# A change to a kernel

A Trainium2 kernel in raw Bass. Each change is traced through the code before it is run; then its result is given, and at the end why.

## The inputs

The reference program's inputs, by name, type and shape:

~~~text
L0_attn_x: float32 [4, 1024, 512]
L0_attn_norm1_w: float32 [512]
L0_attn_wq: float32 [512, 256]
L0_attn_wk: float32 [512, 256]
L0_attn_wv: float32 [512, 512]
L0_attn_w_ig: float32 [512, 8]
L0_attn_b_ig: float32 [8]
L0_attn_w_fg: float32 [512, 8]
L0_attn_b_fg: float32 [8]
L0_attn_w_og: float32 [512, 512]
L0_attn_mh_w: float32 [512]
L0_attn_w_out: float32 [512, 512]
L0_attn_norm2_w: float32 [512]
L0_attn_w_gate: float32 [512, 2048]
L0_attn_w_up: float32 [512, 2048]
L0_attn_w_down: float32 [2048, 512]
L0_ffn_lut: float32 [16]
L0_ffn_gate_idx: int32 [1376, 512]
L0_ffn_up_idx: int32 [1376, 512]
L0_ffn_down_idx: int32 [512, 1376]
~~~

## The kernel

This version passes the check below. Parts that the changes do not touch are left out, as marked.

~~~python
import concourse.bass as bass
from concourse import mybir
from contextlib import ExitStack
import numpy as np
P = 128
D = 512
KT = D // P
H = 8
DQ = 32
DV = 64
VS = DV + 1
G = 2
HG = H // G
BATCH, SEQ = 4, 1024
TOK = 512
NB = TOK // P
HALVES = SEQ // TOK
FF, INTER, LUT = 2048, 1376, 16
NF = -(-INTER // P)
NFP = 12
NM = FF // P
# ... lines 22 to 79 left out
    def __init__(self, sem, per_pass, names, credit=0, ahead=0):
        self.sem, self.per_pass, self.names, self.credit, self.ahead = sem, per_pass, names, credit, ahead
# ... lines 82 to 84 left out
        b, half = at
# ... lines 86 to 93 left out
    def __init__(self, sem, per_pass, names, early, credit=0):
# ... lines 95 to 103 left out
class Tiles:
    def __init__(self, sems, per_pass, done):
        self.gate = Steps(sems["pe_gate"], per_pass, ["done"], credit=done)
        self.up = Steps(sems["pe_up"], per_pass, ["done"], credit=2 + done)
        self.down = Steps(sems["pe_down"], per_pass, ["done"], credit=2 + done)
        self.tanh = Steps(sems["act_tanh"], per_pass, ["done"], credit=done)
        self.hid = Steps(sems["act_hid"], per_pass, ["hi"], credit=done)
        self.gated = Steps(sems["vec_gate"], per_pass, ["done"], credit=1 + done)
        self.hm = Steps(sems["vec_hm"], per_pass, ["done"], credit=1 + done)
        self.low = Steps(sems["pool_hid"], per_pass, ["lo"], credit=1 + done)
def program(nc, x, w_attn, w_gates, norm1, b_gates, mh_w, norm2, w_mlp, lut, idx, out):
# ... lines 115 to 117 left out
    with ctx:
        def sb(name, shape, dt=f32):
            return ctx.enter_context(nc.sbuf_tensor(name, shape, dt))
        def sem(name):
            return ctx.enter_context(nc.semaphore(name))
# ... lines 123 to 130 left out
        WQ = [sb(f"qk_w_{s}", [P, KT, D], f32r) for s in ("hi", "lo")]
        with nc.sbuf_tensor("look_w", [P, 16, D], f32) as look_w:
# ... lines 133 to 135 left out
        WVO = [sb(f"vo_w_{s}", [P, 2, KT, D], f32r) for s in ("hi", "lo")]
        WO = [sb(f"out_w_{s}", [P, KT, D], f32r) for s in ("hi", "lo")]
# ... lines 138 to 142 left out
        with nc.sbuf_tensor("first_rows", [P, 12, D], f32) as first_rows:
            pass
        W3 = sb("gud", [P, 2, 3, 2, D], f32r)
        XN = [sb(f"xn_{i}", [P, NB, D]) for i in range(2)]
        XH = [[sb(f"act{i}_{s}", [P, KT, TOK], f32r) for s in ("hi", "lo")] for i in range(2)]
        th = sb("th", [P, TOK])
        hm = sb("hm", [P, TOK])
# ... lines 150 to 155 stand in the diff
        va = sb("va", [P, NB * H * VS + P - VS])
        qbd = sb("qbd", [P, HG, P])
        ar = sb("ar", [P, HG, P])
# ... lines 159 to 173 left out
        tf = sb("tf", [P, NB, H])
        ef = sb("ef", [P, NB, H])
        st6 = sb("st6", [P, NB, 6])
# ... lines 177 to 182 stand in the diff
        rh = sb("rh", [P, H])
        ident = sb("ident", [P, P])
        maskd = sb("maskd", [P, P])
# ... lines 186 to 195 left out
        def og(half):
            return XN[1 - half]
        def rows(at):
            o = first_rows[:, 8:12, :] if here(at, SECOND) else XN[1 - at[1]]
# ... lines 200 to 217 left out
        xn_first = first_rows[:, 0:NB, :]
        ar2, ex2, ct2, qbd2 = [first_rows[:, NB + i, :].rearrange("p (h n) -> p h n", h=HG) for i in range(4)]
        rest = [look_w[:, i * NB:(i + 1) * NB, :] for i in range(4)]
# ... lines 221 to 226 left out
        ACC = [ctx.enter_context(nc.psum_tensor(f"acc{i}", [P, D], f32)) for i in range(NB)]
        GB = ctx.enter_context(nc.psum_tensor("gate_bank", [P, TOK], f32))
        UB = ctx.enter_context(nc.psum_tensor("up_bank", [P, TOK], f32))
# ... lines 230 to 235 left out
        ld_dn = [sem(f"ld_dn{i}") for i in range(2)]
# ... lines 237 to 270 left out
        vec_w = sem("vec_w")
# ... lines 272 to 290 left out
        act_qkT = Steps(sem("act_qkT"), NB, ["part", "done"])
        act_v = Steps(sem("act_v"), NB, ["done"])
        act_o = Steps(sem("act_o"), NB, ["done"])
# ... lines 294 to 299 stand in the diff
        vec_o = Steps(sem("vec_o"), NB, ["done"])
        vec_qkT = Steps(sem("vec_qkT"), NB, ["lo"], credit=-NB)
        vec_unit = Steps(sem("vec_unit"), UNITS, ["weights", "before", "heads", "update", "state"])
        vec_norm = Steps(sem("vec_norm"), NB, ["size", "floor", "inverse", "divided", "squares", "sums", "mean", "scaled", "gated"])
        vec_hoT = Steps(sem("vec_hoT"), NB, ["lo"])
        vec_x1 = Steps(sem("vec_x1"), NB, ["x1", "stats", "mv", "ms", "ms2"])
# ... lines 306 to 316 stand in the diff
        pool_norm = Steps(sem("pool_norm"), NB, ["root"])
        pool_x1 = Steps(sem("pool_x1"), NB, ["root"])
        pool_ln = Steps(sem("pool_ln"), 1, ["root", "root1"], ahead=1)
        vec_rest = Steps(sem("vec_rest"), 2 * NB, ["done"], credit=1 - BATCH * HALVES * 2 * NB)
# ... lines 321 to 331 left out
        GHO = Tiles(tile_sems, NF, BATCH * HALVES * (NM - NF))
        POOL_CONSTS = 9
        IDENT_DONE = 3
        FIRST, SECOND, TAIL = (0, 0), (0, 1), (BATCH, 0)
        def here(at, place):
            return isinstance(at[0], int) and at == place
        def previous(at):
            return at[0], at[1] - 1
# ... lines 340 to 375 left out
        def raw_part(m):
            return raw_mlp[:, (0, 2, 1, 3)[m % 4], 0:3 * D].rearrange("p (g n) -> p g n", g=3)
        def pick(at, u, even, odd):
            return odd if here(at, FIRST) and u % 2 else even
        def xt_bank(at, i):
            return ACC[2 + i % 2] if here(at, FIRST) else (B, A, GB, UB)[i]
        def ho_bank(at, i):
            return B if not here(at, FIRST) else UB if i < NB - 1 else GB
        def pj_bank(at, n):
            return ACC[2 + n % 2] if here(at, SECOND) and n < 2 * NB else AB[n % 2]
        def chunk_stored(e, at, i):
            e.wait_ge(st_qk[i], at[0] * (HALVES * 32) + (at[1] * 32 + 32))
# ... lines 388 to 392 left out
        def stack_loaded(at, u):
            return at[0] * (HALVES * NB * 96) + ((at[1] - 1) * NB + u // 2 + 1) * 96
        def max_loaded(at, j):
            return at[0] * (HALVES * NB * 8) + (at[1] * NB // 2 + j // 2 + 1) * 16
        def raw_w(kind, k):
            return XN[1][:, k, :] if kind == 1 else raw_gu[:, k // 2, (k % 2) * D:(k % 2 + 1) * D]
        def w_part(s, kind):
            return WQ[s] if kind == 0 else WVO[s][:, kind - 1, :, :] if kind < 3 else WO[s]
        def loads(of, at, t):
            b, half = at
            if of is MLP:
                return b * (NM * 16) + ((half * NM + t) // 2 + 1) * 16
            done = BATCH * HALVES * (NM - NF) // 2
            return b * (NF * 16) + (done + (half * NF + t) // 2 + 1) * 16
        def slot(of, at, t):
            return (at[1] * (NM if of is MLP else NF) + t) % 2
        PRE = (0, -1)
        def tiles_left(e, steps, at):
            if not here(at, FIRST):
                e.wait_ge(steps.sem, steps.before(previous(at)))
        def wait(e, steps, at, k, name="done"):
            e.wait_ge(steps.sem, steps.of(at, k, name))
        block = ctx.enter_context(nc.Block())
        @block.sync
        def _(sp):
            sp.sem_inc(ld_x[0], 16)
            sp.sem_inc(st_w, 16)
            for i in range(NB):
                sp.sem_inc(st_qk[i], 32)
            for z in range(2):
                sp.sem_inc(st_out[z], 16)
                sp.sem_inc(ld_gu[z], 16 * NM // 2)
                sp.sem_inc(ld_dn[z], 16 * NM // 2)
            for i in (2, 3):
                sp.dma_start(XN[0][:, i, :], x[i * P:(i + 1) * P, :]).then_inc(ld_first[i], 16)
# ... lines 428 to 602 left out
            sp.dma_start(ghost_parts[NF - 1, pad:P, 4 * D:6 * D], va[pad:P, 0:2 * D]).then_inc(st_pad, 16)
            sp.wait_ge(ld_vo[0], 32 + 32 * HALVES * (BATCH - 1))
            sp.wait_ge(ld_vo[1], 32 * HALVES * (BATCH - 1))
            sp.wait_ge(st_xt, 32 * (BATCH * HALVES - 1))
            sp.wait_ge(st_x1, 16 * BATCH * HALVES)
            blocks = [(BATCH + n // HALVES, n % HALVES) for n in range(BATCH * HALVES)]
            for n, at in enumerate(blocks):
                half = at[1]
                for t in range(NF):
# ... lines 612 to 618 left out
                    if t in (1, 2) and n + 1 < len(blocks):
                        if t == 1 and n:
                            wait(sp, GHO.up, blocks[n - 1], NF - 1)
# ... lines 622 to 624 left out
                    if t == 3:
                        if n:
                            wait(sp, vec_out, blocks[n - 1], NB - 1)
                            sp.dma_start(rows_of(out, (n - 1) * TOK), rest[1 - half]).then_inc(st_out[1 - half], 16)
                        else:
                            wait(sp, vec_out, (BATCH, -1), NB - 1)
                            sp.dma_start(rows_of(mlp_rows, (BATCH * HALVES - 1) * TOK), XN[0][:]).then_inc(st_mlp[0], 16)
                    if t == 4:
                        sp.wait_ge(st_out[half], 16 * (n // 2 + 1))
                        sp.dma_start(rest[half], rows_of(x, n * TOK)).then_inc(ld_rest[0], 16)
                    if t == 5:
                        sp.wait_ge(vec_rest.sem, vec_rest.before(at))
                        sp.dma_start(rest[2], rows_of(x1_rows, n * TOK)).then_inc(ld_rest[1], 16)
                    if t == 6:
# ... lines 639 to 641 left out
                        sp.dma_start(rest[3], rows_of(mlp_rows, n * TOK)).then_inc(ld_rest[2], 16)
            last = blocks[-1]
            for i in range(NB):
                first = (BATCH * HALVES - 1) * TOK + i * P
                wait(sp, vec_out, last, i)
                sp.dma_start(out[first:first + P, :], rest[last[1]][:, i, :]).then_inc(st_out[last[1]], 16)
# ... lines 648 to 650 left out
        def _(pe):
            pe.sem_inc(pe_unit.sem, 1)
            pe.sem_inc(MLP.up.sem, 2)
            pe.sem_inc(MLP.down.sem, 2)
# ... lines 655 to 663 left out
            def toks(i):
                return slice(i * P, (i + 1) * P)
            def proj(at, n, begin=0, end=3 * KT):
                kind, i = n // NB, n % NB
                if begin:
# ... lines 669 to 675 stand in the diff
                    pass
                elif n < 2:
                    wait(pe, vec_xT, previous(at), NB - 2 + n, "lo")
                elif n < NB + 2:
                    wait(pe, act_qk, at, n - 2, "k")
                elif n < 2 * NB + 2:
                    wait(pe, act_v, at, n - 2 - NB)
                else:
# ... lines 684 to 689 stand in the diff
                    mm.then_inc((pe_qk, pe_v, pe_o)[kind].sem, 1)
            def transposes(dst, srcs, stage):
                for k, s in enumerate(srcs):
                    mm = pe.transpose(dst[:, k * P:(k + 1) * P], s, ident[:])
                mm.then_inc(stage.sem, 1)
            def q_k_T(at, i):
                wait(pe, act_qk, at, i, "k")
                if i:
                    wait(pe, act_qkT, at, i - 1, "done")
                    if not here(at, FIRST):
                        wait(pe, vec_qkT, at, i - 1, "lo")
# ... lines 701 to 704 left out
            def unit_1(at, u):
# ... lines 706 to 719 left out
                if u % 2 and u >= 3:
                    wait(pe, vec_hoT, at, u // 2 - 1, "lo")
# ... lines 722 to 743 left out
            def ho_T(at, i):
# ... lines 745 to 749 left out
                elif i < NB - 1:
                    wait(pe, vec_hoT, at, i - 1, "lo")
                else:
                    wait(pe, act_qkT, SECOND, NB - 1, "done")
                    wait(pe, vec_qkT, SECOND, NB - 1, "lo")
                f = hn[:, :, :].rearrange("p h d -> p (h d)")
                transposes(ho_bank(at, i), [f[:, k * P:(k + 1) * P] for k in range(KT)], pe_hoT)
            def out_proj(at, i):
                wait(pe, vec_hoT, at, NB - 1, "lo")
# ... lines 759 to 767 left out
                split((ACC[i] if here(at, FIRST) else AB[i % 2])[:], [pair(XH[at[1]], S_, k, toks(i)) for k in range(KT)],
                      [pair(WO, S_, k, S_) for k in range(KT)]).then_inc(pe_out.sem, 1)
            def h2_T(at, i):
# ... lines 771 to 774 left out
                    wait(pe, vec_x1, at, i + 2, "x1")
                else:
                    wait(pe, vec_h2S, at, i - 2, "scaled")
# ... lines 778 to 784 stand in the diff
                    if i >= 2:
                        wait(pe, vec_xT, at, i - 2, "lo")
                elif i < 2:
                    wait(pe, vec_h2S, at, i + 2, "scaled")
                else:
                    wait(pe, MLP.gated if i == 2 else MLP.hm, previous(at), NM - 1)
                transposes(xt_bank(at, i), [src[:, i, k * P:(k + 1) * P] for k in range(KT)], pe_xT)
            def gate(of, at, t, act, stage=None):
                z = slot(of, at, t)
                if of is MLP and here(at, FIRST):
                    pe.wait_ge(mlp_lo[0], t + 1)
                else:
                    pe.wait_ge(ld_gu[z], loads(of, at, t))
                if t == 0 and stage:
                    wait(pe, act_qkT, stage, NB - 1, "done")
                    wait(pe, vec_qkT, stage, NB - 1, "lo")
                else:
                    wait(pe, of.gated, at, t - 1)
                if t == 0:
                    if of is MLP:
                        wait(pe, vec_h2T, at, NB - 1, "lo")
                        if not stage:
                            wait(pe, vec_xT, at, NB - 1, "lo")
                    elif here(at, TAIL):
                        wait(pe, vec_xT, previous(at), NB - 1, "lo")
                    else:
                        n = (at[0] - BATCH) * HALVES + at[1]
                        pe.wait_ge(ld_xt[n % 2], 32 * ((n + 1) // 2))
                    pe.sem_inc(pe_passed, 1)
                split(GB[:], [(W3[:, z, 0, 0, toks(k)], W3[:, z, 0, 1, toks(k)]) for k in range(KT)],
                      [pair(act, S_, k, S_) for k in range(KT)]).then_inc(of.gate.sem, 1)
            def up(of, at, t, act, stage=None):
                z = slot(of, at, t)
                if t == 0 and stage:
                    wait(pe, vec_rows, stage, 0, "factors")
                else:
# ... lines 821 to 826 stand in the diff
                    pe.wait_ge(vec_out.sem, vec_out.before(at))
                    if here(at, FIRST):
                        wait(pe, vec_h2S, at, NB - 1, "scaled")
                if of is MLP and here(at, FIRST):
                    pe.wait_ge(mlp_lo[1], t + 1)
                else:
                    pe.wait_ge(ld_dn[z], loads(of, at, t))
                wait(pe, of.hid, at, t, "hi")
                for i in range(NB):
                    for n in range(2):
                        pe.matmul(ACC[i][:], HH[0][:, toks(i)], W3[:, z, 2, n, :], start=t == 0 and n == 0, stop=False)
                wait(pe, of.low, at, t, "lo")
                for i in range(NB):
                    mm = pe.matmul(ACC[i][:], HH[1][:, toks(i)], W3[:, z, 2, 0, :], start=False, stop=t == last)
                mm.then_inc(of.down.sem, 1)
# ... lines 842 to 853 stand in the diff
                wait(pe, act_gates, at, 0, "logits")
                pe.sem_inc(pe_passed, 1)
                for i in range(NB):
                    mm = pe.transpose(UB[:, i * 4 * H:(i + 1) * 4 * H], gts(at)[:, toks(i)], ident[0:4 * H, 0:4 * H])
                mm.then_inc(pe_gates.sem, 1)
            def gate_rows(at):
                wait(pe, act_gates, at, 0, "log")
                if here(at, SECOND):
                    wait(pe, vec_hoT, FIRST, NB - 2, "lo")
                pe.sem_inc(pe_passed, 1)
                for i in range(NB):
                    mm = pe.transpose(UB[0:40, toks(i)], gt[:, i, :], ident[:])
                mm.then_inc(pe_gates.sem, 1)
            def factors(at):
                wait(pe, act_gates, at, 0, "exps")
                wait(pe, vec_rows, at, 0, "a")
                pe.sem_inc(pe_passed, 1)
# ... lines 871 to 978 left out
            for b in range(1, BATCH):
                for half in range(HALVES):
# ... lines 981 to 984 left out
            for n in range(BATCH * HALVES):
                at = (BATCH + n // HALVES, n % HALVES)
                for t in range(NF):
                    gate(GHO, at, t, XH[at[1]])
                    up(GHO, at, t, XH[at[1]])
# ... lines 990 to 996 stand in the diff
                wait(act, pe_xT, at, i)
                if not here(at, PRE) and not here(at, FIRST):
                    wait(act, MLP.up, previous(at), NM - 1)
                act.activation(XH[1 - at[1] % 2][0][:, :, i * P:(i + 1) * P], xt_bank(at, i)[:].rearrange("p (k n) -> p k n", k=KT),
                               ACT.Copy).then_inc(act_xT.sem, 1)
            def tanh(of, at, t, stage=None):
# ... lines 1003 to 1005 left out
                act.wait_ge(of.hm.sem, of.hm.of(at, t, "done") - 1)
                act.activation(th[:], GB[:], ACT.Tanh, scale=0.5).then_inc(of.tanh.sem, 1)
            def hid(of, at, t):
# ... lines 1009 to 1014 stand in the diff
                act.wait_ge(ld_const, 16 * 4)
                act.wait_ge(ld_wg, 16)
                for k in range(KT):
                    act.activation(WG[:, k, 0, :], raw_dn[:, k * 2 * H:(k + 1) * 2 * H], ACT.Copy, scale=n1[:, k:k + 1])\
                        .then_inc(act_w, 1)
            def weights_hi(kind):
                for k in range(KT):
                    if kind == 1:
                        act.wait_ge(ld_wv[k // 2], 16)
                    else:
                        act.wait_ge(ld_wr[k // 2], (16, 0, 32, 48)[kind])
                    if kind < 3:
                        act.activation(w_part(0, kind)[:, k, :], raw_w(kind, k), ACT.Copy, scale=n1[:, k:k + 1]).then_inc(act_w, 1)
                    else:
                        act.activation(w_part(0, kind)[:, k, :], raw_w(kind, k), ACT.Copy).then_inc(act_w, 1)
            def mlp_hi_(m, part):
                z = m % 2
                act.wait_ge(ld_mlp[m % 4], 16 * (m // 4 + 1))
                if m >= 2:
                    act.wait_ge((st_gu, st_dn)[part][z], 16 * (m // 2))
                    wait(act, (MLP.up, MLP.down)[part], FIRST, m - 2)
                kinds = slice(2, 3) if part else slice(0, 2)
                act.activation(W3[:, z, kinds, 0, :], raw_part(m)[:, kinds, :], ACT.Copy).then_inc(mlp_hi[part], 1)
# ... lines 1038 to 1047 left out
            def look_step(at, n, what):
# ... lines 1049 to 1070 left out
                else:
# ... lines 1072 to 1075 left out
                    ins = act.activation(level_of(n, what), bit0(), ACT.Identity, bias=lt[:, 2 * what:2 * what + 1],
                                         scale=ld[:, what:what + 1])
                ins.then_inc(look_act, 1)
                if what == "z" and n + 1 < (LEFT if here(at, TAIL) else PER_PAIR):
                    if n:
                        act.wait_ge(look_act, in_act(at, n - 1, "m3"))
                        act.wait_ge(look_b0, count(at, PER_PAIR, n))
                        act.sem_inc(act_passed, 1)
                    load_idx(at, n + 1)
            def upper(at, n):
                act.wait_ge(look_vec, in_vec(at, n, STEPS_V))
                if n > span_of(look_kind(at))[0]:
                    pair_stored(act, at, n - 1)
                act.activation(pair[:, 0, :].bitcast(f32r), level_of(n, 2), ACT.Copy).then_inc(ghost_hi, 1)
# ... lines 1090 to 1098 stand in the diff
                wait(act, pe_gates, at, 0, "logits")
                if here(at, SECOND):
                    wait(act, vec_o, FIRST, NB - 1)
                act.activation(gts(at)[:, :], UB[0:4 * H, :], ACT.Copy).then_inc(act_gates.sem, 1)
            def gate_logs(at):
                wait(act, vec_rows, at, 0, "biased")
                act.activation(gt[:, :, 0:H], gn2[:, :, 0:H], ACT.Tanh, scale=1 / CAP).then_inc(act_gates.sem, 1)
                act.activation(tf[:, :, :], gn2[:, :, H:], ACT.Tanh, scale=1 / CAP).then_inc(act_gates.sem, 1)
                wait(act, act_gates, at, 0, "tanh_f")
                act.activation(ef[:, :, :], tf[:, :, :], ACT.Exp, scale=-CAP).then_inc(act_gates.sem, 1)
                wait(act, act_gates, at, 0, "exp")
                act.activation(gt[:, :, 32:40], ef[:, :, :], ACT.Ln, bias=1.0).then_inc(act_gates.sem, 1)
            def gate_rows(at):
                wait(act, pe_gates, at, 0, "rows")
                if here(at, FIRST):
                    act.wait_ge(vec_w, 3 * KT)
# ... lines 1115 to 1118 left out
                act.activation(rows(at)[1], UB[32:40, :], ACT.Copy).then_inc(act_gates.sem, 1)
            def exps(at):
# ... lines 1121 to 1123 left out
                act.activation(rwe[96:96 + H, :], rows(at)[2], ACT.Copy).then_inc(act_gates.sem, 1)
# ... lines 1125 to 1128 left out
            def load_max(at, j):
                if j == 0:
                    act.wait_ge(st_max, at[0] * (HALVES * 16) + (at[1] * 16 + 16))
# ... lines 1132 to 1135 left out
            def qk(at, i):
# ... lines 1137 to 1143 left out
                act.activation(qn(at, i), bank[:, 0:H * DQ], ACT.Copy, scale=R1[:, 1, i:i + 1]).then_inc(act_qk.sem, 1)
                act.activation(kn_(at)[:, i, :], bank[:, H * DQ:], ACT.Copy, scale=R1[:, 0, i:i + 1]).then_inc(act_qk.sem, 1)
            def qkT_(at, i):
                wait(act, pe_qkT, at, i)
                both = GB[:, :].rearrange("p (z g n) -> p z g n", z=2, g=G)
                if here(at, FIRST):
                    for z in range(2):
                        act.activation(qkT_first[:, z, :, i * P:(i + 1) * P], both[:, z], ACT.Copy).then_inc(act_qkT.sem, 1)
# ... lines 1152 to 1154 left out
                act.activation(part_rows(at, i)[0], GB[:], ACT.Copy).then_inc(act_qkT.sem, 1)
                act.activation(qT[:, :, i * P:(i + 1) * P], both[:, 0], ACT.Copy).then_inc(act_qkT.sem, 1)
            def store_qk(at, i):
                if here(at, FIRST):
                    return
                wait(act, vec_qkT, at, i, "lo")
# ... lines 1161 to 1163 left out
            def v(at, i):
# ... lines 1165 to 1167 left out
                act.activation(va_(at)[:, i * H * VS:(i + 1) * H * VS].rearrange("p (h d) -> p h d", h=H)[:, :, 0:DV],
                               pj_bank(at, NB + i)[:].rearrange("p (h d) -> p h d", h=H), ACT.Copy,
                               scale=r1[at[1]][:, 0, i:i + 1]).then_inc(act_v.sem, 1)
# ... lines 1171 to 1215 left out
            def qbd_(at, u):
# ... lines 1217 to 1220 left out
                for h in range(HG):
                    act.activation(pick(at, u, qbd, qbd2)[:, h, :], qkT_first[:, 0, g, j * P:(j + 1) * P], ACT.Copy,
                                   scale=bdm[:, h:h + 1]).then_inc(act_qbd.sem, 1)
            def unit(at, u):
# ... lines 1225 to 1233 left out
                for h in range(HG):
                    ins = act.activation(pick(at, u, ex, ex2)[:, h, :], mq[:, j % 2, g * HG + h, :], ACT.Exp,
                                         bias=rn[:, c + h:c + h + 1], scale=-1.0)
# ... lines 1237 to 1241 left out
            def units_first():
# ... lines 1243 to 1283 left out
                for i in range(NB):
# ... lines 1285 to 1287 left out
                    act.activation(XH[0][0][:, :, i * P:(i + 1) * P], ct[:, :, :] if i % 2 else qbd[:, :, :],
                                   ACT.Copy).then_inc(act_h2T.sem, 1)
# ... lines 1290 to 1294 left out
            def tiles(at):
                mb = previous(at)
                stage = None if here(at, TAIL) else at
                def h2_T(i):
                    wait(act, vec_h2S, at, i, "scaled")
                    wait(act, pe_out, at, i)
                    act.activation(XH[at[1]][0][:, :, i * P:(i + 1) * P], ct[:, :, :] if i % 2 else qbd[:, :, :],
                                   ACT.Copy).then_inc(act_h2T.sem, 1)
                for t in range(NM):
# ... lines 1304 to 1319 left out
                    if looks(at) and not stage:
                        if t == 0:
                            act.wait_ge(ld_vo[0], 32 + 32 * HALVES * (BATCH - 1))
                            act.wait_ge(ld_vo[1], 32 * HALVES * (BATCH - 1))
# ... lines 1324 to 1332 left out
                if stage:
                    for i in range(NB):
                        x_T(at, i)
                hid(MLP, mb, NM - 1)
# ... lines 1337 to 1339 left out
            for b in range(1, BATCH):
                for half in range(HALVES):
# ... lines 1342 to 1346 left out
            tiles(TAIL)
            for n in range(BATCH * HALVES):
# ... lines 1349 to 1355 stand in the diff
                dve.sem_inc(steps.sem, 1)
            def ln_stats(at, xs, par, loads):
                if not here(at, PRE):
                    dve.wait_ge(ld_x[par], loads)
                for i in range(NB):
                    if here(at, PRE):
                        dve.wait_ge(ld_first[i], 16)
                    dve.bn_stats(st6[:, i, :], xs[:, i, :]).then_inc(vec_ln.sem, 1)
                wait(dve, vec_ln, at, 0, f"stats{NB - 1}")
                dve.sem_inc(vec_passed, 1)
                for i in range(NB):
                    dve.bn_aggr(mv[:, i, :], st6[:, i, :]).then_inc(vec_ln.sem, 1)
# ... lines 1368 to 1383 stand in the diff
            def gates_lo():
                for k in range(KT):
                    dve.wait_ge(act_w, k + 1)
                    dve.scalar_tensor_tensor(WG[:, k, 1, :], raw_dn[:, k * 2 * H:(k + 1) * 2 * H], n1[:, k:k + 1],
                                             WG[:, k, 0, :].bitcast(f32), ALU.mult, ALU.subtract).then_inc(vec_w, 1)
            def weights_lo(kind, ks=range(KT)):
                for k in ks:
                    dve.wait_ge(act_w, (kind + 1) * KT + k + 1)
                    dve.scalar_tensor_tensor(w_part(1, kind)[:, k, :], raw_w(kind, k), n1[:, k:k + 1],
# ... lines 1393 to 1412 stand in the diff
            def const(ins):
                nonlocal n
                n += 1
                ins.then_inc(vec_const, 1)
            const(dve.tensor_reduce(bdm[:], ident[:].rearrange("p (h d) -> p h d", h=HG), AX.X, ALU.add))
            const(dve.tensor_copy(rep[:, :, :], ident[0:H, 0:H].unsqueeze(2).to_broadcast([H, H, DQ])))
            const(dve.tensor_scalar(mhb[:], mhb[:], 0.5, None, ALU.mult))
            const(dve.tensor_tensor(ld[:], lt[:, 1::2], lt[:, 0::2], ALU.subtract))
            weights_lo(1)
# ... lines 1422 to 1435 left out
            def choose(at, n, q):
# ... lines 1437 to 1441 left out
                dve.sem_inc(vec_passed, 1)
                dve.copy_predicated(level_of(n, lower), mask_of(n, k).bitcast(i32), level_of(n, upper)).then_inc(look_vec, 1)
            def gated(of, at, t):
                wait(dve, of.tanh, at, t)
                dve.scalar_tensor_tensor(th[:], th[:], 1.0, GB[:], ALU.add, ALU.mult).then_inc(of.gated.sem, 1)
            def product(of, at, t):
                wait(dve, of.up, at, t)
                wait(dve, of.gated, at, t)
                dve.wait_ge(of.low.sem, of.low.of(at, t, "lo") - 1)
                dve.scalar_tensor_tensor(hm[:], th[:], 0.5, UB[:], ALU.mult, ALU.mult).then_inc(of.hm.sem, 1)
            def x1_(at, i):
# ... lines 1453 to 1458 left out
                wait(dve, vec_x1, at, i, "stats")
                dve.sem_inc(vec_passed, 1)
                dve.bn_aggr(mv[:, i, :], st6[:, i, :]).then_inc(vec_x1.sem, 1)
                wait(dve, vec_x1, at, i, "mv")
                dve.scalar_tensor_tensor(ve[:, i:i + 1], mv[:, i, 0:1], mv[:, i, 0:1], mv[:, i, 1:2],
                                         ALU.mult, ALU.add).then_inc(vec_x1.sem, 1)
                wait(dve, vec_x1, at, i, "ms")
                dve.tensor_scalar(ve[:, i:i + 1], ve[:, i:i + 1], EPS_RMS, None, ALU.add).then_inc(vec_x1.sem, 1)
            def h2_(at, i):
                wait(dve, pool_x1, at, i, "root")
                if i == 3 and not here(at, FIRST):
                    wait(dve, pe_h2T, at, 0)
                dve.tensor_scalar((h2_rows0 if here(at, FIRST) else h2_rows)[i], XN[at[1]][:, i, :], rs[:, i:i + 1], None,
                                  ALU.mult).then_inc(vec_h2.sem, 1)
            def h2_scale(at, i):
                wait(dve, pe_h2T, at, i)
                if i >= 2:
                    wait(dve, act_h2T, at, i - 2, "hi")
                    wait(dve, vec_h2T, at, i - 2, "lo")
                dst = ct if i % 2 else qbd
                src = ACC[i] if here(at, FIRST) else AB[i % 2]
                dve.tensor_tensor(dst[:, :, :], src[:].rearrange("p (k n) -> p k n", k=KT),
                                  n2[:].unsqueeze(2).to_broadcast([P, KT, P]), ALU.mult).then_inc(vec_h2S.sem, 1)
# ... lines 1482 to 1525 left out
            def gate_factors(at):
# ... lines 1527 to 1534 left out
                row(at, "bound", dve.tensor_tensor(rw[64:64 + H, :], g_, mx[:, 1:], ALU.subtract))
# ... lines 1536 to 1539 left out
            def open_gate(at, i):
# ... lines 1541 to 1546 left out
                dve.scalar_tensor_tensor(og(at[1])[:, i, :], to[i % 2][:], 1.0, mhb[:], ALU.add, ALU.mult)\
                    .then_inc(vec_o.sem, 1)
            def qkT_lo(at, i):
                wait(dve, act_qkT, at, i, "done")
                high, low = part_rows(at, i)
                dve.tensor_tensor(low, GB[:], high.bitcast(f32), ALU.subtract).then_inc(vec_qkT.sem, 1)
# ... lines 1553 to 1560 stand in the diff
                    qkT_lo(at, 1)
                    dve.wait_ge(st_mlp[1 - at[1]], at[0] * 16)
                gate_sum(at)
# ... lines 1564 to 1569 left out
                if here(at, FIRST):
                    x_T(FIRST, 0)
                    x_T(FIRST, 1)
                row_factors(at)
                if here(at, FIRST):
                    x_T(FIRST, 2)
                    x_T(FIRST, 3)
# ... lines 1577 to 1584 left out
            def weights(at, u):
# ... lines 1586 to 1590 left out
                dve.tensor_tensor(pick(at, u, ct, ct2)[:, :, :],
                                  pick(at, u, B, ACC[1])[:].rearrange("p (h n) -> p h n", h=HG),
                                  pick(at, u, ex, ex2)[:, :, :], ALU.mult).then_inc(vec_unit.sem, 1)
            def unit_2(at, u):
# ... lines 1595 to 1598 left out
                dve.tensor_tensor(tt[:, :, :], pick(at, u, B, ACC[1])[:, 0:HG * VS].rearrange("p (h n) -> p h n", h=HG),
                                  factor(j, 0, g * HG, HG, VS), ALU.mult).then_inc(vec_unit.sem, 1)
                wait(dve, vec_unit, at, u, "before")
                dve.tensor_tensor(hr[:, g * HG:(g + 1) * HG, :],
                                  pick(at, u, A, ACC[0])[:].rearrange("p (h n) -> p h n", h=HG)[:, :, 0:VS],
                                  tt[:, :, :], ALU.add).then_inc(vec_unit.sem, 1)
            def unit_3(at, u):
# ... lines 1606 to 1609 left out
                dve.scalar_tensor_tensor(kvc[:, g, :], kvc[:, g, :], rn[:, c:c + 1], pick(at, u, A, ACC[0])[:, 0:VS],
                                         ALU.mult, ALU.add).then_inc(vec_unit.sem, 1)
                wait(dve, vec_unit, at, u, "update")
                dve.tensor_tensor(kv[:, g, :, :], kvc[:, g, :].unsqueeze(1).to_broadcast([P, HG, VS]),
                                  bdm[:].unsqueeze(2).to_broadcast([P, HG, VS]), ALU.mult).then_inc(vec_unit.sem, 1)
# ... lines 1615 to 1695 left out
            def tiles(at):
# ... lines 1697 to 1701 left out
                for t in range(NM):
# ... lines 1703 to 1723 left out
                    if not stage and t == 0:
                        dve.wait_ge(ld_vo[0], 32 + 32 * HALVES * (BATCH - 1))
                        dve.wait_ge(ld_vo[1], 32 * HALVES * (BATCH - 1))
# ... lines 1727 to 1750 left out
                    if looks(at) and t >= (UNITS if stage else 0):
                        look_up(at, steps_taken(look_kind(at), t))
                    if stage:
# ... lines 1754 to 1762 stand in the diff
                    x_T(at, i)
                wait(dve, MLP.down, mb, NM - 1)
                dve.wait_ge(st_x1, b * (16 * HALVES) + (16 * half + 16))
                for i in range(NB):
                    dve.tensor_copy(XN[half][:, i, :], ACC[i][:]).then_inc(vec_out.sem, 1)
            def add_ghosts(at):
                half = at[1] % 2
                wait(dve, GHO.down, at, NF - 1)
                wait(dve, vec_rest, at, 2 * NB - 1)
                for i in range(NB):
                    dve.tensor_tensor(rest[half][:, i, :], rest[half][:, i, :], ACC[i][:], ALU.add).then_inc(vec_out.sem, 1)
            ln_stats(FIRST, xn_first, 1, 16)
# ... lines 1775 to 1777 left out
            for b in range(1, BATCH):
                for half in range(HALVES):
# ... lines 1780 to 1784 left out
            for n in range(BATCH * HALVES):
                at = (BATCH + n // HALVES, n % HALVES)
                half = at[1]
                for t in range(NF):
                    gated(GHO, at, t)
                    product(GHO, at, t)
                    if t == 0 and n == 0:
                        wait(dve, MLP.down, (BATCH, -1), NM - 1)
                        for i in range(NB):
                            dve.tensor_copy(XN[0][:, i, :], ACC[i][:]).then_inc(vec_out.sem, 1)
                    elif t == 0:
                        add_ghosts(previous(at))
                    if t in (8, 9):
                        if t == 8:
                            for z in range(3):
                                dve.wait_ge(ld_rest[z], 16 * (n + 1))
                        for i in range(NB):
                            if t == 9:
# ... lines 1803 to 1809 stand in the diff
            def const(ins):
                nonlocal done
                done += 1
# ... lines 1813 to 1825 left out
            def root(dst, src, n, stage):
                pool.tensor_tensor(dst, src, half_pow[:, 0:n], ALU.pow).then_inc(stage.sem, 1)
            def ln_root(at):
                wait(pool, vec_ln, at, 0, "ve")
                root(rs[:], ve[:], NB, pool_ln)
            def ln_root1(at, par):
                wait(pool, vec_ln, at, 0, "ve1")
# ... lines 1833 to 1837 left out
            pool.sem_inc(MLP.low.sem, 1)
            def out_weights_lo():
                for z in range(2):
                    pool.wait_ge(act_w, 4 * KT + 2 * z + 2)
                    pool.tensor_tensor(WO[1][:, 2 * z:2 * z + 2, :].rearrange("p k n -> p (k n)"), raw_gu[:, z, :],
                                       WO[0][:, 2 * z:2 * z + 2, :].rearrange("p k n -> p (k n)").bitcast(f32),
                                       ALU.subtract).then_inc(pool_w, 1)
            def mlp_lo_(m, part):
                z = m % 2
                pool.wait_ge(mlp_hi[part], m + 1)
                for g in (2,) if part else (0, 1):
                    ins = pool.tensor_tensor(W3[:, z, g, 1, :], raw_part(m)[:, g, :], W3[:, z, g, 0, :].bitcast(f32),
                                             ALU.subtract)
                ins.then_inc(mlp_lo[part], 1)
            def lower(at, n):
                pool.wait_ge(ghost_hi, count(at, PER_PAIR, n + 1))
                pool.tensor_tensor(pair[:, 1, :].bitcast(f32r), level_of(n, 2), pair[:, 0, :], ALU.subtract)\
                    .then_inc(ghost_lo, 1)
            def x1_root(at, i):
                wait(pool, vec_x1, at, i, "ms2")
                root(rs[:, i:i + 1], ve[:, i:i + 1], 1, pool_x1)
# ... lines 1859 to 1864 stand in the diff
                                   ALU.add).then_inc(pool_mq.sem, 1)
            def vw_(at, u):
                j, g = u // G, u % G
# ... lines 1868 to 1875 left out
                pool.tensor_tensor(vw[:, u % 2, :, :], va_(at)[:, c:c + HG * VS].rearrange("p (h n) -> p h n", h=HG),
                                   rn[:, f:f + HG].unsqueeze(2).to_broadcast([P, HG, VS]), ALU.mult)\
                    .then_inc(pool_vw.sem, 1)
            def norm_root(at, j):
                wait(pool, vec_norm, at, j, "mean")
                root(rh[:], sm[:], H, pool_norm)
# ... lines 1882 to 1906 left out
            def tiles(at):
# ... lines 1908 to 1943 left out
                hid(MLP, mb, NM - 1)
            units_first()
            tiles(SECOND)
            for b in range(1, BATCH):
                for half in range(HALVES):
                    tiles((b, half))
            wait(pool, pe_unit, (BATCH, -1), UNITS - 1, "state")
# ... lines 1951 to 1958 stand in the diff
           L0_attn_w_down, L0_ffn_lut, L0_ffn_gate_idx, L0_ffn_up_idx, L0_ffn_down_idx):
    import concourse.bacc as bacc
# ... lines 1961 to 1996 left out
~~~

## The check

Each version is built for the chip and then run in the instruction-level simulator with its race detector on. The run must end, and the outputs must be finite and agree with the reference within bounds. A version can fail by a data race, a semaphore race, a deadlock, NaN or inf, wrong values, a read of memory that it has not written, or a refusal by the build. The simulator fills memory that was never written with NaN and refuses most reads of bytes that still belong to an earlier tile. The race detector takes semaphore waits and drains, with what follows from them, as order. Queue order serves between TensorE's matmuls and transposes, except in the row-tile case below; on another engine it does not order a compute instruction's write after an earlier compute instruction's read, whatever the distance. It also counts as data races, when nothing orders them, two engines on one PSUM bank and 32-partition quadrant, reads included; two matmuls from different row tiles of one tiling mode into one bank and quadrant; and two Pool instructions in which different Q7 cores both read or both write the same 16 partitions, the cores being counted from each operand's start partition. A wait on an engine's compute instruction covers its earlier compute instructions. Most reads of SBUF or PSUM bytes last written under another tensor's name are refused, padding included.

## Change 1, to the kernel above

~~~diff
--- before.py
+++ after.py
@@ -150,6 +150,7 @@
         with nc.sbuf_tensor("kn_first", [P, NB, H * DQ], f32) as kn_first:
             pass
         HH = [sb(f"hidden_{s}", [P, TOK], f32r) for s in ("hi", "lo")]
+        HL = [XH[0][s][:, 0, :] for s in range(2)]
         qT = sb("qT", [P, G, TOK])
         stack = sb("stack", [P, 2, 2, HG * P], f32r)
         kn = sb("kn", [P, NB, H * DQ])
@@ -177,6 +178,7 @@
         mv = sb("mv", [P, NB, 2])
         ve = sb("ve", [P, NB])
         rs = sb("rs", [P, NB])
+        shift = sb("shift", [P, NB // 2])
         r1 = [sb(f"r1_{i}", [P, 3, NB]) for i in range(2)]
         nm = sb("nm", [P, H])
         sm = sb("sm", [P, H])
@@ -294,6 +296,8 @@
         act_unit = Steps(sem("act_unit"), UNITS, ["exp"])
         act_hoT = Steps(sem("act_hoT"), NB, ["hi"])
         act_h2T = Steps(sem("act_h2T"), NB, ["hi"])
+        act_xn = sem("act_xn")
+        vec_shift = sem("vec_shift")
         act_xT = Steps(sem("act_xT"), NB, ["hi"], ahead=NB)
         ROWS = ["natural", "summed", "scaled", "biased", "m0", "g0", "cum", "a", "max", "inter", "keys", "bound", "carry", "factors"]
         vec_rows = Steps(sem("vec_rows"), 1, ROWS)
@@ -306,11 +310,12 @@
         vec_h2 = Steps(sem("vec_h2"), NB, ["done"])
         vec_h2S = Steps(sem("vec_h2S"), NB, ["scaled"])
         vec_h2T = Steps(sem("vec_h2T"), NB, ["lo"], credit=1)
-        LN = [f"stats{i}" for i in range(NB)] + [f"mv{i}" for i in range(NB)] + ["ve", "r2", "vr", "ve1"] \
-            + [f"xn{i}" for i in range(NB)] + ["r1q", "r1h"]
+        LN = [f"stats{i}" for i in range(NB)] + [f"mv{i}" for i in range(NB)] + ["ve"] \
+            + [f"xn{i}" for i in range(NB)] + ["r2", "vr", "ve1", "r1q", "r1h"]
         vec_ln = Steps(sem("vec_ln"), 1, LN, ahead=1)
         vec_xT = Steps(sem("vec_xT"), NB, ["lo"], ahead=NB)
         vec_out = Steps(sem("vec_out"), NB, ["done"], credit=1)
+        pe_last = sem("pe_last")
         pool_mq = Steps(sem("pool_mq"), NB, ["done"])
         act_qbd = Steps(sem("act_qbd"), UNITS, ["h0", "h1", "h2", "h3"])
         pool_vw = Steps(sem("pool_vw"), UNITS, ["done"])
@@ -669,7 +674,8 @@
                     pass
                 elif i == 0:
                     if here(at, FIRST):
-                        pe.wait_ge(vec_w, (kind + 2) * KT)
+                        if kind:
+                            pe.wait_ge(vec_w, (kind + 2) * KT)
                     elif kind and looks(at):
                         pe.wait_ge(ld_vo[kind - 1], at[0] * 64 + (32 * at[1] - 32))
                 if begin:
@@ -684,6 +690,8 @@
                     wait(pe, act_o, at, n - 2 - 2 * NB)
                 for c in range(begin, end):
                     k, (a, w) = c // 3, ((0, 0), (0, 1), (1, 0))[c % 3]
+                    if here(at, FIRST) and n == 0 and c % 3 == 0:
+                        pe.wait_ge(vec_w, KT + k + 1)
                     mm = pe.matmul(pj_bank(at, n)[:], XH[at[1]][a][:, k, toks(i)], w_part(w, kind)[:, k, :],
                                    start=c == 0, stop=c == 3 * KT - 1)
                 if end == 3 * KT:
@@ -778,7 +786,13 @@
                 f = (h2_rows0 if here(at, FIRST) else h2_rows)[i]
                 transposes(ACC[i] if here(at, FIRST) else AB[i % 2], [f[:, k * P:(k + 1) * P] for k in range(KT)], pe_h2T)
             def x_T(at, i, src):
-                wait(pe, vec_ln, at, 0, f"xn{i}")
+                if here(at, PRE):
+                    if i % 2:
+                        pe.wait_ge(act_xn, i // 2 + 1)
+                    else:
+                        wait(pe, vec_ln, at, 0, f"xn{i // 2}")
+                else:
+                    wait(pe, vec_ln, at, 0, f"xn{i}")
                 if here(at, PRE):
                     pass
                 elif here(at, FIRST):
@@ -821,6 +835,15 @@
                     wait(pe, of.hm, at, t - 1)
                 split(UB[:], [(W3[:, z, 1, 0, toks(k)], W3[:, z, 1, 1, toks(k)]) for k in range(KT)],
                       [pair(act, S_, k, S_) for k in range(KT)]).then_inc(of.up.sem, 1)
+            def down_last(at):
+                z = slot(GHO, at, NF - 1)
+                pe.wait_ge(ld_dn[z], loads(GHO, at, NF - 1))
+                wait(pe, GHO.hid, at, NF - 1, "hi")
+                wait(pe, GHO.low, at, NF - 1, "lo")
+                for i in range(NB):
+                    for n in range(2):
+                        pe.matmul(ACC[i][:], HL[0][:, toks(i)], W3[:, z, 2, n, :], start=False, stop=False)
+                    pe.matmul(ACC[i][:], HL[1][:, toks(i)], W3[:, z, 2, 0, :], start=False, stop=True).then_inc(pe_last, 1)
             def down(of, at, t, last):
                 z = slot(of, at, t)
                 if t == 0:
@@ -842,12 +865,14 @@
             def gates(at):
                 if here(at, FIRST):
                     pe.wait_ge(vec_w, KT)
-                wait(pe, vec_xT, previous(at), NB - 1, "lo")
+                wait(pe, act_xT, previous(at), NB - 1, "hi")
                 tiles_left(pe, MLP.hm, at)
                 if here(at, SECOND):
                     wait(pe, vec_rows, FIRST, 0, "factors")
                 for k in range(KT):
                     pe.matmul(UB[0:4 * H, :], WG[:, k, :, :], XH[at[1]][0][:, k, :], start=k == 0, stop=False)
+                wait(pe, vec_xT, previous(at), NB - 1, "lo")
+                for k in range(KT):
                     mm = pe.matmul(UB[0:2 * H, :], WG[:, k, 0, :], XH[at[1]][1][:, k, :], start=False, stop=k == KT - 1)
                 mm.then_inc(pe_gates.sem, 1)
             def natural(at):
@@ -990,7 +1015,7 @@
                     of, place, k = behind
                     down(of, place, k, NM - 1 if of is MLP else NF - 1)
                     behind = (GHO, at, t)
-            down(GHO, at, NF - 1, NF - 1)
+            down_last(at)
         @block.scalar
         def _(act):
             def x_T(at, i):
@@ -1009,6 +1034,9 @@
                 wait(act, of.hm, at, t)
                 act.wait_ge(of.down.sem, of.down.of(at, t, "done") - 1)
                 act.activation(HH[0][:], hm[:], ACT.Copy).then_inc(of.hid.sem, 1)
+            def hid_last(at):
+                wait(act, GHO.hm, at, NF - 1)
+                act.activation(HL[0], hm[:], ACT.Copy).then_inc(GHO.hid.sem, 1)
             def load_idx(at, n):
                 act.dma_start(ix[:, n % 2, :], part_of(idx, at, n, D)).then_inc(ld_idx[n % 2], 16)
             def gates_hi():
@@ -1090,9 +1118,13 @@
             for i in (0, 1):
                 act.dma_start(XN[0][:, i, :], x[i * P:(i + 1) * P, :]).then_inc(ld_first[i], 16)
             gates_hi()
-            weights_hi(0)
+            act.wait_ge(vec_shift, 1)
+            for i in (1, 3):
+                act.activation(XN[0][:, i, :], XN[0][:, i, :], ACT.Identity, bias=shift[:, i // 2:i // 2 + 1],
+                               scale=rs[:, i:i + 1]).then_inc(act_xn, 1)
             for i in range(NB):
                 x_T(PRE, i)
+            weights_hi(0)
             weights_hi(1)
             act.wait_ge(vec_const, 4)
             def logits(at):
@@ -1349,7 +1381,10 @@
                 at = (BATCH + n // HALVES, n % HALVES)
                 for t in range(NF):
                     tanh(GHO, at, t)
-                    hid(GHO, at, t)
+                    if n == BATCH * HALVES - 1 and t == NF - 1:
+                        hid_last(at)
+                    else:
+                        hid(GHO, at, t)
         @block.vector
         def _(dve):
             for steps in (vec_out, vec_h2T, vec_rest, MLP.hm, MLP.gated):
@@ -1368,16 +1403,23 @@
                 wait(dve, vec_ln, at, 0, f"mv{NB - 1}")
                 dve.tensor_scalar(ve[:], mv[:, :, 1], EPS_LN, None, ALU.add).then_inc(vec_ln.sem, 1)
             def ln_square(at):
-                wait(dve, pool_ln, at, 0, "root")
                 dve.tensor_tensor(ve[:], rs[:], rs[:], ALU.mult).then_inc(vec_ln.sem, 1)
                 wait(dve, vec_ln, at, 0, "r2")
                 dve.tensor_tensor(ve[:], ve[:], mv[:, :, 1], ALU.mult).then_inc(vec_ln.sem, 1)
                 wait(dve, vec_ln, at, 0, "vr")
                 dve.tensor_scalar(ve[:], ve[:], EPS_RMS, None, ALU.add).then_inc(vec_ln.sem, 1)
-            def ln_apply(at, xs, par):
-                for i in range(NB):
+            def ln_apply(at, xs):
+                wait(dve, pool_ln, at, 0, "root")
+                if here(at, PRE):
+                    dve.scalar_tensor_tensor(shift[:], mv[:, 1::2, 0], -1.0, rs[:, 1::2], ALU.mult, ALU.mult)\
+                        .then_inc(vec_shift, 1)
+                for i in range(0, NB, 2 if here(at, PRE) else 1):
                     dve.tensor_scalar(xs[:, i, :], xs[:, i, :], mv[:, i, 0:1], rs[:, i:i + 1], ALU.subtract, ALU.mult)\
                         .then_inc(vec_ln.sem, 1)
+                if here(at, PRE):
+                    wait(dve, vec_ln, at, 0, "xn1")
+                    dve.sem_inc(vec_ln.sem, 2)
+            def ln_scales(at, par):
                 wait(dve, pool_ln, at, 0, "root1")
                 dve.tensor_scalar(r1[par][:, 1, :], r1[par][:, 0, :], QSCALE, None, ALU.mult).then_inc(vec_ln.sem, 1)
                 dve.tensor_scalar(r1[par][:, 2, :], r1[par][:, 0, :], 0.5, None, ALU.mult).then_inc(vec_ln.sem, 1)
@@ -1393,20 +1435,17 @@
                                              w_part(0, kind)[:, k, :].bitcast(f32), ALU.mult, ALU.subtract).then_inc(vec_w, 1)
             ln_stats(PRE, XN[0], 0, 16)
             dve.wait_ge(ld_const, 16 * 4)
+            ln_apply(PRE, XN[0])
             gates_lo()
             ln_square(PRE)
-            ln_apply(PRE, XN[0], 0)
             def x_T(at, i):
                 wait(dve, act_xT, at, i, "hi")
                 dve.tensor_tensor(XH[1 - at[1] % 2][1][:, :, i * P:(i + 1) * P], xt_bank(at, i)[:].rearrange("p (k n) -> p k n", k=KT),
                                   XH[1 - at[1] % 2][0][:, :, i * P:(i + 1) * P].bitcast(f32), ALU.subtract).then_inc(vec_xT.sem, 1)
-            x_T(PRE, 0)
-            weights_lo(0, [0])
-            x_T(PRE, 1)
-            weights_lo(0, [1])
-            x_T(PRE, 2)
-            x_T(PRE, 3)
-            weights_lo(0, [2, 3])
+            for i in range(NB):
+                x_T(PRE, i)
+            weights_lo(0)
+            ln_scales(PRE, 0)
             dve.wait_ge(pool_const, POOL_CONSTS)
             dve.wait_ge(ld_mh, 16)
             n = 0
@@ -1553,8 +1592,9 @@
             def front(at):
                 gate_sums(at)
                 if here(at, FIRST):
+                    ln_apply(FIRST, xn_first)
                     ln_square(FIRST)
-                    ln_apply(FIRST, xn_first, 1)
+                    ln_scales(FIRST, 1)
                     weights_lo(2)
                 else:
                     qkT_lo(at, 0)
@@ -1754,9 +1794,10 @@
                         if t == 11:
                             ln_stats(at, XN[1 - half], 1 - half, b * 16 + (16 + 16 * half))
                         if t == 12:
+                            ln_apply(at, XN[1 - half])
                             ln_square(at)
                         if t == 13:
-                            ln_apply(at, XN[1 - half], 1 - half)
+                            ln_scales(at, 1 - half)
                 if not stage:
                     return
                 for i in range(NB):
@@ -1803,7 +1844,10 @@
                                 wait(dve, vec_rest, at, i)
                             dve.tensor_tensor(rest[half][:, i, :], rest[half][:, i, :], rest[t - 6][:, i, :], ALU.add)\
                                 .then_inc(vec_rest.sem, 1)
-            add_ghosts(at)
+            wait(dve, vec_rest, at, 2 * NB - 1)
+            for i in range(NB):
+                dve.wait_ge(pe_last, i + 1)
+                dve.tensor_tensor(rest[half][:, i, :], rest[half][:, i, :], ACC[i][:], ALU.add).then_inc(vec_out.sem, 1)
         @block.gpsimd
         def _(pool):
             done = 0
@@ -1859,6 +1903,9 @@
             def hid(of, at, t):
                 wait(pool, of.hid, at, t, "hi")
                 pool.tensor_tensor(HH[1][:], hm[:], HH[0][:].bitcast(f32), ALU.subtract).then_inc(of.low.sem, 1)
+            def hid_last(at):
+                wait(pool, GHO.hid, at, NF - 1, "hi")
+                pool.tensor_tensor(HL[1], hm[:], HL[0].bitcast(f32), ALU.subtract).then_inc(GHO.low.sem, 1)
             def mq_(at, j):
                 pool.wait_ge(ld_max[j % 2], max_loaded(at, j))
                 pool.tensor_tensor(mq[:, j % 2, :, :], mq[:, j % 2, :, :], maskd[:].unsqueeze(1).to_broadcast([P, H, P]),
@@ -1951,8 +1998,12 @@
             pool.memset(va[:, 0:2 * D], 0.0).then_inc(pool_pad, 1)
             tiles(TAIL)
             for n in range(BATCH * HALVES):
+                at = (BATCH + n // HALVES, n % HALVES)
                 for t in range(NF):
-                    hid(GHO, (BATCH + n // HALVES, n % HALVES), t)
+                    if n == BATCH * HALVES - 1 and t == NF - 1:
+                        hid_last(at)
+                    else:
+                        hid(GHO, at, t)
 _INS = ["x", "w_attn", "w_gates", "norm1", "b_gates", "mh_w", "norm2", "w_mlp", "lut", "idx"]
 def kernel(L0_attn_x, L0_attn_norm1_w, L0_attn_wq, L0_attn_wk, L0_attn_wv, L0_attn_w_ig, L0_attn_b_ig, L0_attn_w_fg,
            L0_attn_b_fg, L0_attn_w_og, L0_attn_mh_w, L0_attn_w_out, L0_attn_norm2_w, L0_attn_w_gate, L0_attn_w_up,
~~~

### Trace

1. The diff, in order:
   - `HL` aliases `XH[0][s][:, 0, :]`, [128, 512] f32r. `shift` is a new [128, 2] SBUF tensor, 8 bytes per partition.
   - New semaphores `act_xn`, `vec_shift`, `pe_last`. `LN` is reordered, still 18 names.
   - `proj` in FIRST waits `vec_w` per `k`. PE `x_T` in PRE waits `act_xn` or `xn0`/`xn1`.
   - `down_last` writes ACC[0..3] from `HL`.
   - `gates` waits `act_xT` before its first group on `UB`, and `vec_xT` only before the second group.
   - Scalar: rows 1 and 3 of `XN[0]` normalised in place; x_T before `weights_hi(0)`; `hid_last`.
   - Vector: `ln_apply` before `ln_square`, new `ln_scales`, last add per bank. Pool: `hid_last`.

2. Last ghost tile. The last block is n = 7, at = (7, 1), so its `gate` and `up` read `XH[1]`. Does anything still use `XH[0]`, its alias `HL`? Block 6 read it; `hid_last` waits `GHO.hm` for tile 10 of block 7. That product waits `GHO.up` of the same tile, and PE's wait covers its earlier matmuls. The next-block branch needs `n + 1 < len(blocks)`, so at n = 7 it is not taken. Scalar writes `HL[0]`, Pool writes `HL[1]` after `hid`, and PE waits both. Both are written before the first read, under the same tensor names.

3. `down_last` uses `start=False`, and NF-1 = 10 is not the first tile, so the banks already hold the sum. `behind` has tile 9 issued before it. Each ACC[i] is one full 2 KiB bank; `pe_last` becomes i+1 after bank i finishes, and Vector waits i+1 before reading ACC[i]. PE then writes other banks only. `GHO.down` for that tile is no longer incremented, but its waiter, the removed `add_ghosts(at)`, is gone too. The removed wait on `vec_rest` is restated in the new tail.

4. `LN` positions in a pass: stats 1-4, mv 5-8, ve 9, xn 10-13, r2 14, vr 15, ve1 16, r1q 17, r1h 18. In PRE, `range(0, 4, 2)` gives xn0 for row 0 and xn1 for row 2. Vector waits xn1, then `sem_inc` 2, reaching 13. Then r2, vr, ve1, r1q, r1h reach 18. PE waits xn0 for i = 0 and xn1 for i = 2. The added increment comes after a wait for the pending ones, so no reordering can satisfy a wait early.

5. Does Scalar read `shift`, `rs` and `XN[0]` rows 1 and 3 safely? `vec_shift` follows Vector's wait on Pool's root, and follows the `bn_stats` reads. The value is rs·x − mean·rs, as before. The later `rs` write for FIRST waits `vec_ln` of FIRST. Vector gets there after `x_T(PRE)`, which waits `act_xT`, later on Scalar than the two activations. That closes.

6. Is there a start-up cycle? Vector's `ln_apply` needs Pool's root; Scalar needs `vec_shift` after `gates_hi`; `gates_lo` needs `act_w` 1-4 from `gates_hi`. PE needs `act_xn`. Vector `x_T` needs `act_xT`, then `weights_lo(0)` needs `act_w` 5-8 from `weights_hi(0)`, which now follows Scalar's x_T. The per-k wait `KT + k + 1` gives 5..8 and matches those increments. No cycle appears in the printed lines.

7. `ln_square` after `ln_apply`: the wait on "root" moved into `ln_apply`, earlier on the same engine, so `ve` is still overwritten only after Pool read it. `ln_scales` waits `root1`, which waits ve1 and so covers the `mv` and `rs` reads of both functions. In tiles both calls sit at t = 12, with `ln_scales` at 13. Closed.

8. `gates`. Before: `wait(pe, vec_xT, previous(at), NB - 1, "lo")` stood ahead of every matmul. Now the first four matmuls, `pe.matmul(UB[0:4 * H, :], ...)`, come after only `wait(pe, act_xT, previous(at), NB - 1, "hi")`. The operand side is sound: they read `XH[at[1]][0]`, the high part Scalar wrote, and the low part is read after the moved wait. What of the destination?

9. `xt_bank(at, i)` gives `(B, A, GB, UB)[i]` except in FIRST. For gates(FIRST), previous is (0, -1), which is PRE, so row block i = 3 sits in `UB`. Scalar's x_T(PRE, 3) reads `UB` and increments `act_xT`. Vector's `x_T` then does `wait(dve, act_xT, at, i, "hi")` and reads `xt_bank(at, i)[:]`, the same `UB` on all 128 partitions, to form the low part. That read starts only after the very increment which now releases PE. PE writes `UB` partitions 0 to 31 with start at k = 0.

10. Does some other wait order them? gates(FIRST) also waits `vec_w` ≥ KT = 4, but Vector issues `gates_lo`, which makes those four, before `x_T(PRE, 0)`. `tiles_left` waits nothing in FIRST. The PE x_T(PRE, 3) transpose precedes Vector's read rather than following it. A remaining closer would be an earlier PE instruction waiting `vec_xT` 3, such as `proj` n = 1. The PE call order for FIRST is in lines left out. Yet `gates` carries its own `vec_w` ≥ 4, which would be redundant after a FIRST projection that needs `vec_w` 5 and up, so gates appears to come first.

11. The same question for later blocks, such as at = (1, 0): x_T of the preceding position again puts i = 3 in `UB`. `tiles_left` waits the last `MLP.hm`, and Vector produces that inside its t loop, ahead of its x_T calls. It does not cover the read of `UB` either. In SECOND, previous is FIRST and the banks are ACC[2] and ACC[3], so that pass is untouched.

12. By the Trainium skill's PSUM page, a TensorE write and a VectorE read on one bank and quadrant at once is a collision, and the guard must be by bank and quadrant. Here the overwritten bytes are also still needed for the low part. The detector counts the missing order whatever the timing.

13. The ghost tail, layer-norm reorder and Scalar normalisation close. The fault met first is the unordered pair on `UB`: the first gates matmul against Vector's low-part read of block 3. It depends on the unseen PE order only if a projection runs ahead of gates. The forecast is a data race.

Verdict before the run: it fails with a data race (chance of passing: 13 in 100).

### Result

The version failed with a data race.

~~~text
PsumBankConflict: PSUM bank conflict (core 0): PE WRITE(up_bank) and the earlier DVE READ(up_bank) both use PSUM bank 5, partitions 0-31, and nothing orders them: the earlier instruction is DVE instruction #23 and engine PE is only synchronized with DVE instructions through #16.
Prior Instruction I-18903 : DVE TensorTensor wait:S[act_xT]>=4 out=[dt.float32r@act0_lo_set+384:[[2048, 128], [512, 4], [1, 128]]] in=[dt.float32@up_bank_set:[[512, 128], [1, 512]], dt.float32@act0_hi_set+384:[[2048, 128], [512, 4], [1, 128]]] op=AluOpType.subtract  update:S[vec_xT]++1
Current Instruction I-1794 :  PE Matmult wait:S[act_xT]>=4 out=[dt.float32@up_bank_set:[[512, 32], [1, 512]]] in=[dt.float32r@act0_hi_set:[[2048, 128], [1, 512]], dt.float32r@gates_w_set:[[128, 128], [1, 32]]] start_tensor_calc=True stop_tensor_calc=False tile_size=(128, 32) tile_position=(0, 0) 
~~~

## Trying a fix

Step 9 found this: PE I-1794 waits only `act_xT` >= 4 and writes `up_bank`, bank 5, partitions 0-31, while DVE instruction #23, I-18903, reads it; PE knows DVE only through #16. The `vec_xT` wait must precede the first write; it also covers the later blocks of step 11.

~~~diff
--- before.py
+++ after.py
@@ -866,5 +866,5 @@
                 if here(at, FIRST):
                     pe.wait_ge(vec_w, KT)
-                wait(pe, act_xT, previous(at), NB - 1, "hi")
+                wait(pe, vec_xT, previous(at), NB - 1, "lo")
                 tiles_left(pe, MLP.hm, at)
                 if here(at, SECOND):
@@ -872,5 +872,4 @@
                 for k in range(KT):
                     pe.matmul(UB[0:4 * H, :], WG[:, k, :, :], XH[at[1]][0][:, k, :], start=k == 0, stop=False)
-                wait(pe, vec_xT, previous(at), NB - 1, "lo")
                 for k in range(KT):
                     mm = pe.matmul(UB[0:2 * H, :], WG[:, k, 0, :], XH[at[1]][1][:, k, :], start=False, stop=k == KT - 1)
~~~

Vector increments `vec_xT` after its read of `UB`, and it has itself waited for `act_xT`, so the one wait orders both readers and both operands before the first matmul. No count changes, and the unchanged kernel waited here too, so no cycle is likely. The accumulation is only regrouped. The remaining risk is a hidden fault in the reordered layer norm, whose other waiters are partly left out, or in the ghost tail. Chance of passing: 83 in 100.

The patched version passed the check.

The run confirms that putting the `vec_xT` wait before the first write to `UB` closes the reported pair and that no other checked fault appears; the patched version was not run on a chip. It cures the fault. It gives up the early start of the high matmuls in `gates`. The later blocks' pair was not tested alone.

## Why change 1 failed

The deciding rule is that two engines need an order between accesses to one bank and 32-partition quadrant; it comes from the Trainium skill's PSUM page and the check. Before the change, `wait(pe, vec_xT, previous(at), NB - 1, "lo")` ahead of the first matmul protected these lines.

A chip would be exposed too: the page gives PSUM_COLLISION with wrong reads, and the matmul overwrites values the low part still needs. That is not run.

The trace in hindsight. Steps 8 to 10 decided it. Counted from the printed Vector lines, `gates_lo` ends at #16 and the fourth `x_T(PRE, i)` subtract is #23, so the message agrees with a `vec_w` wait that does not cover the subtract. The result settles the doubt in step 10: no earlier PE instruction had waited for that subtract. Step 11's claim for later blocks is supported by the printed lines, and the patched version restores the wait there, but it still rests on the unseen PE order, since `proj` with `n` = 1, if issued ahead of `gates`, would carry the `vec_xT` wait for `NB - 1`; that pair was not reported by a run. The patched version passed with the lines of steps 2 to 7, so the check shows no fault there.

To carry over. When a change swaps a wait on the last reader of a PSUM bank for a wait on an earlier reader, check the destination bank of the released matmul as well as its operands, for each place the bank function can return.
